# A change to a kernel

A Trainium2 kernel in Tile for eight cores. Each change is traced through the code before it is run; then its result is given, and at the end why.

## The inputs

From the reference program:

~~~python
kernel_name = 'mk_sandwich_d1_jaxref_r8_5a1ea3'
~~~

The reference program's inputs, by name, type and shape, before any split over the cores:

~~~text
L0_attn_x: bfloat16 [8, 512, 128]
L0_attn_ln_gamma: bfloat16 [128]
L0_attn_ln_beta: bfloat16 [128]
L0_attn_w_qkv: bfloat16 [128, 3072]
L0_attn_w_out: bfloat16 [1024, 128]
L0_ffn_centroids: bfloat16 [8, 128]
L0_ffn_ln_g: bfloat16 [8, 128]
L0_ffn_ln_b: bfloat16 [8, 128]
L0_ffn_w1: bfloat16 [8, 512, 128]
L0_ffn_b1: bfloat16 [8, 512]
L0_ffn_w2: bfloat16 [8, 128, 512]
L0_ffn_b2: bfloat16 [8, 128]
~~~

## The kernel

This version passes the check below.

~~~python
import numpy as np
import ml_dtypes
from concourse import bass, mybir
from concourse.masks import make_identity
BF = mybir.dt.bfloat16
F32 = mybir.dt.float32
U32 = mybir.dt.uint32
ALU = mybir.AluOpType
ACTF = mybir.ActivationFunctionType
AX = mybir.AxisListType
EPS = 1e-5
def input_shard_spec():
    return {"L0_attn_x": (("core_a", "core_b", "hbm"), None, None)}
def _rope_tables():
    inv = 1.0 / 10000.0 ** (np.arange(0, 64, 2, dtype=np.float64) / 64)
    c = np.arange(512)
    tok = (c % 128) * 4 + c // 128
    pos = np.maximum(tok - 1, 0)
    ang = inv[:, None] * pos[None, :]
    cos, sin = np.cos(ang), np.sin(ang)
    cosb = np.concatenate([cos] * 4, 0)
    sinb = np.concatenate([-sin, sin, -sin, sin], 0)
    cosn = np.stack([cos, cos], 1).reshape(64, 512)
    sinn = np.stack([sin, -sin], 1).reshape(64, 512)
    two = lambda a: np.concatenate([a, a], 0)
    return np.stack([cosb, sinb, two(cosn), two(sinn)], 1).astype(ml_dtypes.bfloat16)
NDT = 6
NW2 = 14
NWARM = 9
def kernel(tc, ins, outs):
    nc = tc.nc
    E = mybir.EngineType
    x, out = ins["L0_attn_x"], outs[0]
    wqkv_d, wout_d = ins["L0_attn_w_qkv"], ins["L0_attn_w_out"]
    trig_d = nc.inline_tensor(_rope_tables(), name="trig_tab")
    ident_d = nc.inline_tensor(np.eye(128).astype(ml_dtypes.bfloat16), name="ident_tab")
    with (
        tc.sbuf_pool(name="const", bufs=1) as cp,
        tc.sbuf_pool(name="work", bufs=1) as wp,
        tc.sbuf_pool(name="rot", bufs=3) as rp,
        tc.psum_pool(name="psc", bufs=3) as psc,
        tc.psum_pool(name="pg", bufs=2) as pg,
        tc.manual_schedule(engines={E.PE, E.Activation, E.DVE, E.Pool, E.SP}),
    ):
        x_sb = cp.tile([128, 4, 128], BF, name="x_sb")
        wqkv = cp.tile([128, 3072], BF, name="wqkv")
        ident = cp.tile([128, 128], BF, name="ident")
        ident32 = cp.tile([128, 128], F32, name="ident32")
        gam = cp.tile([128, 2], BF, name="gam")
        trig = cp.tile([128, 4, 512], BF, name="trig")
        wout = cp.tile([128, 8, 128], BF, name="wout")
        w1T = cp.tile([128, 1, 4096], BF, name="w1T")
        w2T = cp.tile([128, 4, 1024], BF, name="w2T")
        b1T = cp.tile([128, 1, 32], BF, name="b1T")
        lng = cp.tile([128, 2, 8], BF, name="lng")
        centT = cp.tile([128, 8], BF, name="centT")
        centF = cp.tile([128, 8], F32, name="centF")
        centC = cp.tile([128, 8], F32, name="centC")
        cmat = cp.tile([128, 128], F32, name="cmat")
        b1f = cp.tile([128, 32], F32, name="b1f")
        lngf = cp.tile([128, 2, 8], F32, name="lngf")
        b2 = cp.tile([8, 128], BF, name="b2")
        nc.sync.dma_start(out=x_sb[:], in_=x[0].rearrange("(p t) d -> p t d", t=4))
        nc.scalar.dma_start(out=ident[:], in_=ident_d[:])
        with nc.allow_non_contiguous_dma(reason="small columns"):
            nc.scalar.dma_start(out=gam[:, 0:1], in_=ins["L0_attn_ln_gamma"].rearrange("(p o) -> p o", o=1))
            nc.scalar.dma_start(out=gam[:, 1:2], in_=ins["L0_attn_ln_beta"].rearrange("(p o) -> p o", o=1))
        nc.scalar.dma_start(out=wqkv[:, 0:1024], in_=wqkv_d[:, 0:1024])
        nc.sync.dma_start(out=wqkv[:, 1024:2048], in_=wqkv_d[:, 1024:2048])
        nc.sync.dma_start(out=trig[:], in_=trig_d[:])
        nc.sync.dma_start(out=wqkv[:, 2048:3072], in_=wqkv_d[:, 2048:3072])
        nc.sync.dma_start(out=wout[:], in_=wout_d.rearrange("(g p) d -> p g d", p=128))
        with nc.allow_non_contiguous_dma(reason="small columns"):
            nc.sync.dma_start(out=lng[:, 0, :], in_=ins["L0_ffn_ln_g"].rearrange("e d -> d e"))
            nc.sync.dma_start(out=lng[:, 1, :], in_=ins["L0_ffn_ln_b"].rearrange("e d -> d e"))
            nc.sync.dma_start(out=centT[:], in_=ins["L0_ffn_centroids"].rearrange("e d -> d e"))
        nc.sync.dma_start(out=b2[:], in_=ins["L0_ffn_b2"][:, :])
        nc.sync.dma_start_transpose(out=b1T[:], in_=ins["L0_ffn_b1"].rearrange("e (g p) -> (e g) p", p=128))
        nc.sync.dma_start_transpose(out=w1T[:], in_=ins["L0_ffn_w1"].rearrange("e f d -> (e f) d"))
        nc.sync.dma_start_transpose(out=w2T[:], in_=ins["L0_ffn_w2"].rearrange("e d f -> (e d) f"))
        mhalf = cp.tile([128, 4], F32, name="mhalf")
        nc.gpsimd.memset(mhalf[:], -0.5)
        V1 = wp.tile([128, 4, 16, 65], BF, name="V1")
        nc.gpsimd.memset(V1[:, :, :, 64:65], 1.0)
        rank = cp.tile([128, 4, 8], F32, name="rank")
        for e in range(8):
            nc.gpsimd.memset(rank[:, :, e:e + 1], 8.0 - e)
        H = [slice(0, 2), slice(2, 4)]
        def rsqrt(dst, src):
            n = src.shape[1]
            nc.gpsimd.tensor_tensor(out=dst, in0=src, in1=mhalf[:, 0:n], op=ALU.pow)
        def new4(name):
            return wp.tile([128, 4], F32, name=name)
        def stats(src, st, mv, ts):
            for t in ts:
                nc.vector.bn_stats(out=st[:, t, :], in_=src[:, t, :])
            for t in ts:
                nc.vector.bn_aggr(out=mv[:, t, :], in_=st[:, t, :])
        def stat_tiles(name):
            return wp.tile([128, 4, 6], F32, name=f"st_{name}"), wp.tile([128, 4, 2], F32, name=f"mv_{name}")
        warm = cp.tile([128, 512], BF, name="warm")
        nc.vector.memset(warm[:], 0.0)
        pw = psc.tile([128, 512], F32, name="sc")
        for _ in range(NWARM):
            nc.tensor.matmul(pw[:], lhsT=warm[:, 0:128], rhs=warm[:], start=True, stop=True)
        st0, mv0 = stat_tiles("x")
        v0, r0 = new4("v0"), new4("r0")
        for h in range(2):
            stats(x_sb, st0, mv0, (2 * h, 2 * h + 1))
            nc.vector.tensor_scalar(out=v0[:, H[h]], in0=mv0[:, H[h], 1], scalar1=1.0 + EPS, scalar2=EPS * EPS, op0=ALU.mult, op1=ALU.add)
            rsqrt(r0[:, H[h]], v0[:, H[h]])
        xh = wp.tile([128, 4, 128], BF, name="xh")
        gamf = wp.tile([128, 2], F32, name="gamf")
        nc.vector.tensor_copy(out=gamf[:], in_=gam[:])
        xnT = wp.tile([128, 512], BF, name="xnT")
        for h in range(2):
            pT = pg.tile([128, 256], BF, name="g")
            for j in range(2):
                t = 2 * h + j
                nc.vector.tensor_scalar(out=xh[:, t, :], in0=x_sb[:, t, :], scalar1=mv0[:, t, 0:1], scalar2=r0[:, t:t + 1], op0=ALU.subtract, op1=ALU.mult)
                nc.tensor.transpose(pT[:, j * 128:(j + 1) * 128], xh[:, t, :], ident[:])
            if h == 0:
                nc.scalar.activation(out=xnT[:, 0:256], in_=pT[:], func=ACTF.Identity, scale=gamf[:, 0:1], bias=gamf[:, 1:2])
            else:
                nc.vector.tensor_scalar(out=xnT[:, 256:512], in0=pT[:], scalar1=gamf[:, 0:1], scalar2=gamf[:, 1:2], op0=ALU.mult, op1=ALU.add)
        nc.gpsimd.tensor_copy(out=ident32[:], in_=ident[:])
        nc.gpsimd.tensor_scalar(out=cmat[:], in0=ident[:], scalar1=-1.0 / 128, scalar2=None, op0=ALU.add)
        QK = wp.tile([128, 2, 8, 512], BF, name="QK")
        wperm = wp.tile([128, 2, 8, 128], BF, name="wperm")
        def mk_wperm(hp, n):
            for s in range(2):
                src = wqkv[:, s * 1024 + hp * 128: s * 1024 + (hp + n) * 128].rearrange("p (h two i) -> p h i two", two=2, i=32)
                dst = wperm[:, s, hp:hp + n, :].rearrange("p g (h i two) -> p (g h) i two", h=2, two=2)
                nc.gpsimd.tensor_copy(out=dst, in_=src)
        def proj_pe(hp, s):
            w = wqkv[:, s * 1024 + hp * 128: s * 1024 + (hp + 1) * 128]
            wr = w.rearrange("p (h two i) -> p h two i", h=2, two=2)
            p = psc.tile([128, 2, 512], F32, name="sc")
            nc.tensor.matmul(p[:, 0, :], lhsT=w, rhs=xnT[:], start=True, stop=True)
            for h in range(2):
                for hf in range(2):
                    o = h * 64 + hf * 32
                    nc.tensor.matmul(p[o:o + 32, 1, :], lhsT=wr[:, h, 1 - hf, :], rhs=xnT[:], start=True, stop=True)
            ab = rp.tile([128, 2, 512], BF, name="ropeab")
            nc.vector.tensor_tensor(out=ab[:], in0=p[:], in1=trig[:, 0:2, :], op=ALU.mult)
            eng = nc.vector if hp == 0 and s == 1 else nc.gpsimd
            eng.tensor_tensor(out=QK[:, s, hp, :], in0=ab[:, 0, :], in1=ab[:, 1, :], op=ALU.add)
        AU = {}
        def proj_u(hp, s):
            u = rp.tile([128, 512], BF, name="ru", bufs=4)
            us = rp.tile([128, 512], BF, name="rus", bufs=4)
            p = pg.tile([128, 512], F32, name="g")
            nc.tensor.matmul(p[:], lhsT=wperm[:, s, hp, :], rhs=xnT[:], start=True, stop=True)
            nc.vector.tensor_tensor(out=u[:], in0=p[:], in1=trig[:, 3, :], op=ALU.mult)
            for b in range(2):
                nc.sync.dma_start(out=us[b:128:2], in_=u[1 - b:128:2])
            AU[hp, s] = (us, p)
        def proj_a(hp, s):
            us, p = AU[hp, s]
            a = rp.tile([128, 512], BF, name="ra", bufs=4)
            nc.vector.tensor_tensor(out=a[:], in0=p[:], in1=trig[:, 2, :], op=ALU.mult)
            nc.gpsimd.tensor_tensor(out=QK[:, s, hp, :], in0=a[:], in1=us[:], op=ALU.add)
        def proj_dma(hp, s):
            if hp < 8:
                proj_u(hp, s)
                proj_a(hp, s)
        def proj_v(half, g):
            p = psc.tile([128, 2, 512], F32, name="sc")
            for j in range(2):
                t = g * 2 + j
                nc.tensor.matmul(p[:, j, :], lhsT=xnT[:, t * 128:(t + 1) * 128], rhs=wqkv[:, 2048 + half * 512: 2560 + half * 512], start=True, stop=True)
            nc.scalar.copy(out=V1[:, g * 2:g * 2 + 2, half * 8:(half + 1) * 8, 0:64], in_=p[:].rearrange("p t (h d) -> p t h d", d=64))
        O = wp.tile([128, 8, 4, 128], BF, name="O")
        OT = wp.tile([128, 8, 4, 128], BF, name="OT")
        P = {}
        def scores(hp, kt):
            if kt == 0:
                P[hp] = wp.tile([128, 4, 2, 512], BF, name="P", bufs=3)
            s = psc.tile([128, 2, 512], F32, name="sc")
            for h in range(2):
                nc.tensor.matmul(s[:, h, :], lhsT=QK[h * 64:(h + 1) * 64, 1, hp, kt * 128:(kt + 1) * 128], rhs=QK[h * 64:(h + 1) * 64, 0, hp, :], start=True, stop=True)
            nc.scalar.activation(out=P[hp][:, kt], in_=s[:], func=ACTF.Exp, scale=0.125)
        def av_mm(hp, h):
            o = pg.tile([128, 4, 65], F32, name="g")
            for qt in range(4):
                for kt in range(4):
                    nc.tensor.matmul(o[:, qt, :], lhsT=P[hp][:, kt, h, qt * 128:(qt + 1) * 128], rhs=V1[:, kt, hp * 2 + h, :], start=kt == 0, stop=kt == 3)
            return o
        def av_out(hp, h, o):
            rs = rp.tile([128, 4, 1], F32, name="rs")
            nc.vector.reciprocal(out=rs[:], in_=o[:, :, 64:65])
            nc.vector.tensor_tensor(out=O[:, hp, :, h * 64:(h + 1) * 64], in0=o[:, :, 0:64], in1=rs[:].to_broadcast([128, 4, 64]), op=ALU.mult)
        def av(hp):
            for h in range(2):
                av_out(hp, h, av_mm(hp, h))
        def otrans_pe(hp):
            p = pg.tile([128, 4, 128], BF, name="g")
            for qt in range(4):
                nc.tensor.transpose(p[:, qt, :], O[:, hp, qt, :], ident[:])
            nc.vector.tensor_copy(out=OT[:, hp], in_=p[:])
        def otrans_dma(hp):
            nc.sync.dma_start_transpose(out=OT[:, hp], in_=O[:, hp].rearrange("p a b -> p (a b)"))
        def av1(hp, h):
            av_out(hp, h, av_mm(hp, h))
        P7 = wp.tile([128, 2, 2, 2, 2, 256], BF, name="P7")
        def scores7(half, g):
            s = psc.tile([128, 2, 2, 256], F32, name="sc")
            for k in range(2):
                kt = 2 * g + k
                for h in range(2):
                    nc.tensor.matmul(s[:, h, k, :], lhsT=QK[h * 64:(h + 1) * 64, 1, 7, kt * 128:(kt + 1) * 128], rhs=QK[h * 64:(h + 1) * 64, 0, 7, half * 256:(half + 1) * 256], start=True, stop=True)
            nc.scalar.activation(out=P7[:, half, g], in_=s[:], func=ACTF.Exp, scale=0.125)
        def sc(hp, i):
            if hp < 7:
                scores(hp, i)
            else:
                scores7(i // 2, i % 2)
        mk_wperm(2, 1)
        proj_pe(0, 0)
        proj_v(0, 0)
        proj_pe(0, 1)
        proj_v(0, 1)
        mk_wperm(3, 1)
        mk_wperm(4, 4)
        proj_u(2, 0)
        proj_u(2, 1)
        sc(0, 0)
        proj_pe(1, 0)
        sc(0, 1)
        proj_pe(1, 1)
        proj_a(2, 0)
        proj_a(2, 1)
        sc(0, 2)
        proj_v(1, 0)
        sc(0, 3)
        proj_v(1, 1)
        proj_dma(3, 0)
        for hp in range(1, 8):
            sc(hp, 0)
            sc(hp, 1)
            proj_dma(hp + 2, 1)
            av1(hp - 1, 0)
            sc(hp, 2)
            sc(hp, 3)
            proj_dma(hp + 3, 0)
            av1(hp - 1, 1)
            if hp - 1 < NDT:
                otrans_dma(hp - 1)
            if hp == 4:
                nc.gpsimd.tensor_copy(out=lngf[:], in_=lng[:])
                nc.gpsimd.tensor_copy(out=b1f[:], in_=b1T[:, 0, :])
                nc.gpsimd.tensor_copy(out=centF[:], in_=centT[:])
        att = [None, None]
        def outproj(hp, half):
            if hp == 0:
                att[half] = psc.tile([128, 2, 128], F32, name="sc")
            for j in range(2):
                nc.tensor.matmul(att[half][:, j, :], lhsT=OT[:, hp, 2 * half + j, :], rhs=wout[:, hp, :], start=hp == 0 and j == 0, stop=hp == 7 and j == 1, skip_group_check=True)
        def av7_mm(half):
            o = pg.tile([128, 2, 2, 65], F32, name="g")
            for h in range(2):
                for j in range(2):
                    for kt in range(4):
                        nc.tensor.matmul(o[:, h, j, :], lhsT=P7[:, half, kt // 2, h, kt % 2, j * 128:(j + 1) * 128], rhs=V1[:, kt, 14 + h, :], start=kt == 0, stop=kt == 3)
            return o
        def av7_out(half, o):
            rs = rp.tile([128, 2, 2, 1], F32, name="rs")
            nc.vector.reciprocal(out=rs[:], in_=o[:, :, :, 64:65])
            nc.vector.tensor_tensor(out=O[:, 7, 2 * half:2 * half + 2, :].rearrange("p j (h d) -> p h j d", h=2), in0=o[:, :, :, 0:64], in1=rs[:].to_broadcast([128, 2, 2, 64]), op=ALU.mult)
        def otrans7(half):
            p = pg.tile([128, 2, 128], BF, name="g")
            for j in range(2):
                nc.tensor.transpose(p[:, j, :], O[:, 7, 2 * half + j, :], ident[:])
            nc.vector.tensor_copy(out=OT[:, 7, 2 * half:2 * half + 2, :], in_=p[:])
        def keep_warm(n):
            pw = psc.tile([128, 512], F32, name="sc")
            for _ in range(n):
                nc.tensor.matmul(pw[:], lhsT=warm[:, 0:128], rhs=warm[:], start=True, stop=True)
        sta, mva = stat_tiles("a")
        st1, mv1 = stat_tiles("1")
        va, ra, v1, v1e, rh, rz, cc1 = (new4(n) for n in ("va", "ra", "v1", "v1e", "rh", "rz", "cc1"))
        x1p = wp.tile([128, 4, 128], F32, name="x1p")
        zh = wp.tile([128, 4, 128], BF, name="zh")
        z = wp.tile([128, 4, 128], F32, name="z")
        zT = wp.tile([128, 512], BF, name="zT")
        def stats2(src, st, mv, h, off):
            for t in (2 * h, 2 * h + 1):
                nc.vector.bn_stats(out=st[:, t, :], in_=src[:, t - off, :])
            for t in (2 * h, 2 * h + 1):
                nc.vector.bn_aggr(out=mv[:, t, :], in_=st[:, t, :])
        def ln_att(h):
            stats2(att[h], sta, mva, h, 2 * h)
            nc.vector.tensor_scalar(out=va[:, H[h]], in0=mva[:, H[h], 1], scalar1=EPS, scalar2=None, op0=ALU.add)
            rsqrt(ra[:, H[h]], va[:, H[h]])
        def resid(h):
            for t in (2 * h, 2 * h + 1):
                nc.vector.scalar_tensor_tensor(out=x1p[:, t, :], in0=att[h][:, t - 2 * h, :], scalar=ra[:, t:t + 1], in1=x_sb[:, t, :], op0=ALU.mult, op1=ALU.add)
            stats2(x1p, st1, mv1, h, 0)
            nc.vector.tensor_scalar(out=v1[:, H[h]], in0=mv1[:, H[h], 1], scalar1=1.0 + EPS, scalar2=EPS * EPS, op0=ALU.mult, op1=ALU.add)
            rsqrt(rh[:, H[h]], v1[:, H[h]])
            if h == 0:
                nc.vector.tensor_scalar(out=negm1[:, H[h]], in0=mv1[:, H[h], 0], scalar1=-1.0, scalar2=None, op0=ALU.mult)
                nc.gpsimd.tensor_tensor(out=nb1[:, H[h]], in0=rh[:, H[h]], in1=negm1[:, H[h]], op=ALU.mult)
        negm1, nb1 = new4("negm1"), new4("nb1")
        zP = []
        def ztrans(h):
            pT = pg.tile([128, 256], BF, name="g")
            for t in (2 * h, 2 * h + 1):
                if h == 0:
                    nc.scalar.activation(out=zh[:, t, :], in_=x1p[:, t, :], func=ACTF.Identity, scale=rh[:, t:t + 1], bias=nb1[:, t:t + 1])
                else:
                    nc.vector.tensor_scalar(out=zh[:, t, :], in0=x1p[:, t, :], scalar1=mv1[:, t, 0:1], scalar2=rh[:, t:t + 1], op0=ALU.subtract, op1=ALU.mult)
                nc.tensor.transpose(pT[:, (t % 2) * 128:(t % 2 + 1) * 128], zh[:, t, :], ident[:])
            zP.append(pT)
        o7a = av7_mm(0)
        av7_out(0, o7a)
        for hp in range(6):
            outproj(hp, 0)
        otrans_pe(6)
        for hp in range(2):
            outproj(hp, 1)
        o7b = av7_mm(1)
        otrans7(0)
        av7_out(1, o7b)
        for hp in range(2, 6):
            outproj(hp, 1)
        outproj(6, 0)
        outproj(7, 0)
        outproj(6, 1)
        ln_att(0)
        otrans7(1)
        outproj(7, 1)
        cen_p = psc.tile([128, 8], F32, name="sc")
        nc.tensor.matmul(cen_p[:], lhsT=cmat[:], rhs=centF[:], start=True, stop=True)
        nc.scalar.copy(out=centC[:], in_=cen_p[:])
        keep_warm(NW2)
        ln_att(1)
        resid(0)
        resid(1)
        xT32 = wp.tile([128, 512], F32, name="xT32")
        px = psc.tile([128, 512], F32, name="sc")
        for t in range(4):
            nc.tensor.transpose(px[:, t * 128:(t + 1) * 128], x1p[:, t, :], ident32[:])
        ztrans(0)
        nc.scalar.copy(out=xT32[:], in_=px[:])
        ztrans(1)
        keep_warm(3)
        HIN = {}
        def mk_hin(e, eng):
            hi = wp.tile([128, 512], BF, name="hin", bufs=4)
            eng.tensor_scalar(out=hi[:], in0=zT[:], scalar1=lngf[:, 0, e:e + 1], scalar2=lngf[:, 1, e:e + 1], op0=ALU.mult, op1=ALU.add)
            HIN[e] = hi
        HH = {}
        L1P = {}
        def l1(e, f):
            if f == 0:
                HH[e] = wp.tile([128, 4, 512], BF, name="h", bufs=3)
            pt = psc.tile([128, 512], F32, name="sc")
            p = pt[:]
            c = e * 4 + f
            nc.tensor.matmul(p, lhsT=w1T[:, 0, c * 128:(c + 1) * 128], rhs=HIN[e][:], start=True, stop=True)
            if (f == 3 and e < 7) or (f == 1 and (e % 2 or e == 0)):
                nc.vector.tensor_scalar(out=HH[e][:, f, :], in0=p, scalar1=b1f[:, c:c + 1], scalar2=0.0, op0=ALU.add, op1=ALU.max)
            else:
                nc.scalar.activation(out=HH[e][:, f, :], in_=p, func=ACTF.Relu, bias=b1f[:, c:c + 1])
        Y = {}
        def l2(e, t):
            if t == 0:
                Y[e] = pg.tile([128, 4, 128], F32, name="g")
            for f in range(4):
                nc.tensor.matmul(Y[e][:, t, :], lhsT=HH[e][:, f, t * 128:(t + 1) * 128], rhs=w2T[:, f, e * 128:(e + 1) * 128], start=f == 0, stop=f == 3)
        hi0 = wp.tile([128, 512], BF, name="hin", bufs=4)
        nc.scalar.activation(out=hi0[:, 0:256], in_=zP[0][:], func=ACTF.Identity, scale=lngf[:, 0, 0:1], bias=lngf[:, 1, 0:1])
        nc.vector.tensor_scalar(out=hi0[:, 256:512], in0=zP[1][:], scalar1=lngf[:, 0, 0:1], scalar2=lngf[:, 1, 0:1], op0=ALU.mult, op1=ALU.add)
        HIN[0] = hi0
        hi1 = wp.tile([128, 512], BF, name="hin", bufs=4)
        for h in range(2):
            nc.vector.tensor_scalar(out=hi1[:, h * 256:(h + 1) * 256], in0=zP[h][:], scalar1=lngf[:, 0, 1:2], scalar2=lngf[:, 1, 1:2], op0=ALU.mult, op1=ALU.add)
        HIN[1] = hi1
        l1(0, 0)
        l1(0, 1)
        for h in range(2):
            nc.scalar.copy(out=zT[:, h * 256:(h + 1) * 256], in_=zP[h][:])
        l1(0, 2)
        l1(0, 3)
        nc.vector.tensor_scalar(out=v1e[:], in0=mv1[:, :, 1], scalar1=EPS, scalar2=None, op0=ALU.add)
        aff_p = psc.tile([128, 4, 8], F32, name="sc")
        for t in range(4):
            nc.tensor.matmul(aff_p[:, t, :], lhsT=xT32[:, t * 128:(t + 1) * 128], rhs=centC[:], start=True, stop=True)
        amax, kmax, alpha = new4("amax"), new4("kmax"), new4("alpha")
        oh = wp.tile([128, 4, 8], F32, name="oh")
        ohb = wp.tile([128, 4, 8], F32, name="ohb")
        ohh = wp.tile([128, 4, 8], BF, name="ohh")
        ysel = wp.tile([128, 4, 128], F32, name="ysel")
        nc.vector.tensor_reduce(out=amax[:], in_=aff_p[:], axis=AX.X, op=ALU.max)
        nc.vector.tensor_tensor(out=oh[:], in0=aff_p[:], in1=amax[:].unsqueeze(2).to_broadcast([128, 4, 8]), op=ALU.is_equal)
        nc.vector.tensor_tensor(out=oh[:], in0=oh[:], in1=rank[:], op=ALU.mult)
        nc.vector.tensor_reduce(out=kmax[:], in_=oh[:], axis=AX.X, op=ALU.max)
        nc.vector.tensor_tensor(out=ohb[:], in0=oh[:], in1=kmax[:].unsqueeze(2).to_broadcast([128, 4, 8]), op=ALU.is_equal)
        mk_hin(2, nc.gpsimd)
        rsqrt(rz[:], v1e[:])
        mk_hin(3, nc.gpsimd)
        for f in range(4):
            l1(1, f)
            l2(0, f)
        nc.vector.tensor_copy(out=ysel[:], in_=Y[0][:])
        nc.vector.tensor_copy(out=ohh[:], in_=ohb[:])
        nc.vector.tensor_tensor(out=amax[:], in0=amax[:], in1=rz[:], op=ALU.mult)
        nc.scalar.activation(out=alpha[:], in_=amax[:], func=ACTF.Tanh, scale=0.5)
        nc.vector.tensor_scalar(out=alpha[:], in0=alpha[:], scalar1=0.5, scalar2=0.5, op0=ALU.mult, op1=ALU.add)
        for t in range(4):
            nc.gpsimd.tensor_scalar(out=z[:, t, :], in0=x1p[:, t, :], scalar1=mv1[:, t, 0:1], scalar2=rz[:, t:t + 1], op0=ALU.subtract, op1=ALU.mult)
        zb = wp.tile([128, 4, 128], F32, name="zb")
        x1c = wp.tile([128, 4, 128], F32, name="x1c")
        ohT = wp.tile([8, 512], BF, name="ohT")
        fo = wp.tile([128, 4, 128], F32, name="fo")
        am6, am7 = new4("am6"), new4("am7")
        stf, mvf = stat_tiles("f")
        vf, rf = new4("vf"), new4("rf")
        def select(e, ts, y):
            nc.vector.copy_predicated(ysel[:, ts, :], ohb[:, ts, e:e + 1].bitcast(U32).to_broadcast([128, ts.stop - ts.start, 128]), y)
        for e in range(1, 6):
            for f in range(4):
                l1(e + 1, f)
                l2(e, f)
            select(e, slice(0, 4), Y[e][:])
            if e + 3 < 8:
                mk_hin(e + 3, nc.gpsimd)
            if e == 2:
                pb = psc.tile([128, 512], BF, name="sc")
                for t in range(4):
                    nc.tensor.transpose(pb[0:8, t * 128:(t + 1) * 128], ohh[:, t, :], ident[:])
                nc.scalar.copy(out=ohT[:], in_=pb[0:8, :])
            if e == 4:
                nc.gpsimd.tensor_tensor(out=am7[:], in0=alpha[:], in1=ohb[:, :, 7], op=ALU.mult)
                nc.gpsimd.tensor_tensor(out=am6[:], in0=alpha[:], in1=am7[:], op=ALU.subtract)
            if e == 3:
                b2p = psc.tile([128, 4, 128], F32, name="sc")
                for t in range(4):
                    nc.tensor.matmul(b2p[:, t, :], lhsT=ohT[:, t * 128:(t + 1) * 128], rhs=b2[:], start=True, stop=True)
                for t in range(4):
                    nc.vector.scalar_tensor_tensor(out=zb[:, t, :], in0=b2p[:, t, :], scalar=alpha[:, t:t + 1], in1=z[:, t, :], op0=ALU.mult, op1=ALU.add)
                nc.gpsimd.tensor_tensor(out=cc1[:], in0=mva[:, :, 0], in1=ra[:], op=ALU.mult)
                for t in range(4):
                    nc.gpsimd.tensor_scalar(out=x1c[:, t, :], in0=x1p[:, t, :], scalar1=cc1[:, t:t + 1], scalar2=None, op0=ALU.subtract)
        Yh = {}
        def l2h(e, h):
            y = pg.tile([128, 2, 128], F32, name="g")
            for j in range(2):
                t = 2 * h + j
                for f in range(4):
                    nc.tensor.matmul(y[:, j, :], lhsT=HH[e][:, f, t * 128:(t + 1) * 128], rhs=w2T[:, f, e * 128:(e + 1) * 128], start=f == 0, stop=f == 3)
            Yh[e, h] = y
        negm = new4("negm")
        fc = wp.tile([128, 4, 128], F32, name="fc")
        every = [wp.tile([128, 8, 2, 128], BF, name=f"every{h}") for h in range(2)]
        mine = [wp.tile([128, 2, 128], BF, name=f"mine{h}") for h in range(2)]
        outv = out.rearrange("r (p t) d -> p r t d", t=4)
        def final_stats(h):
            for t in (2 * h, 2 * h + 1):
                nc.vector.scalar_tensor_tensor(out=fo[:, t, :], in0=Yh[7, h][:, t - 2 * h, :], scalar=am7[:, t:t + 1], in1=zb[:, t, :], op0=ALU.mult, op1=ALU.add)
            stats2(fo, stf, mvf, h, 0)
            nc.vector.tensor_scalar(out=vf[:, H[h]], in0=mvf[:, H[h], 1], scalar1=EPS, scalar2=None, op0=ALU.add)
            rsqrt(rf[:, H[h]], vf[:, H[h]])
            nc.vector.tensor_scalar(out=negm[:, H[h]], in0=mvf[:, H[h], 0], scalar1=-1.0, scalar2=None, op0=ALU.mult)
            for t in (2 * h, 2 * h + 1):
                nc.scalar.activation(out=fc[:, t, :], in_=fo[:, t, :], func=ACTF.Identity, bias=negm[:, t:t + 1], scale=1.0)
        def final_out(h):
            for t in (2 * h, 2 * h + 1):
                nc.vector.scalar_tensor_tensor(out=mine[h][:, t - 2 * h, :], in0=fc[:, t, :], scalar=rf[:, t:t + 1], in1=x1c[:, t, :], op0=ALU.mult, op1=ALU.add)
        def pre7(h):
            select(6, H[h], Yh[6, h][:])
            for t in (2 * h, 2 * h + 1):
                nc.vector.scalar_tensor_tensor(out=zb[:, t, :], in0=ysel[:, t, :], scalar=am6[:, t:t + 1], in1=zb[:, t, :], op0=ALU.mult, op1=ALU.add)
        l1(7, 0)
        l1(7, 1)
        l2h(6, 0)
        l1(7, 2)
        l1(7, 3)
        l2h(6, 1)
        pre7(0)
        pre7(1)
        l2h(7, 0)
        l2h(7, 1)
        with tc.collective(replica_groups=[list(range(8))], shared_outs=[every[0][:], every[1][:]], sems=2) as cc:
            final_stats(0)
            final_out(0)
            inc0 = cc.remote_dma_broadcast_einops(every[0][:].rearrange("p r t d -> p r (t d)"), mine[0][:].rearrange("p t d -> p (t d)"), remote_sem=cc.sems[0], repeat="R p f -> S p R f")
            final_stats(1)
            final_out(1)
            inc1 = cc.remote_dma_broadcast_einops(every[1][:].rearrange("p r t d -> p r (t d)"), mine[1][:].rearrange("p t d -> p (t d)"), remote_sem=cc.sems[1], repeat="R p f -> S p R f")
            cc.wait_inc(cc.sems[0], inc0, acquire=[every[0][:]])
            cc.wait_inc(cc.sems[1], inc1, acquire=[every[1][:]])
        for h in range(2):
            nc.sync.dma_start(out=outv[:, :, 2 * h:2 * h + 2, :], in_=every[h][:])
~~~

## The check

Each version is built for the chip and then run in the instruction-level simulator with its race detector on. The run must end, and the outputs must be finite and agree with the reference within bounds. A version can fail by a data race, a semaphore race, a deadlock, NaN or inf, wrong values, a read of memory that it has not written, or a refusal by the build. The simulator fills memory that was never written with NaN and refuses most reads of bytes that still belong to an earlier tile. Tile gives a tile its slot at its first write; tiles of one tag take their slots in the order in which the code first writes them, while other ready work may be reordered; a deadlock over slots is found when the kernel is built. The race detector takes semaphore waits and drains, with what follows from them, as order. Queue order serves between TensorE's matmuls and transposes, except in the row-tile case below; on another engine it does not order a compute instruction's write after an earlier compute instruction's read, whatever the distance. It also counts as data races, when nothing orders them, two engines on one PSUM bank and 32-partition quadrant, reads included; two matmuls from different row tiles of one tiling mode into one bank and quadrant; and two Pool instructions in which different Q7 cores both read or both write the same 16 partitions, the cores being counted from each operand's start partition. A wait on an engine's compute instruction covers its earlier compute instructions. Most reads of SBUF or PSUM bytes last written under another tensor's name are refused, padding included.

## Change 1, to the kernel above

~~~diff
--- before.py
+++ after.py
@@ -27,6 +27,8 @@
 NDT = 6
 NW2 = 14
 NWARM = 9
+RS_MAX = 1e25
+RS_MIN = 1e-30
 def kernel(tc, ins, outs):
     nc = tc.nc
     E = mybir.EngineType
@@ -80,6 +82,10 @@
         nc.sync.dma_start_transpose(out=w2T[:], in_=ins["L0_ffn_w2"].rearrange("e d f -> (e d) f"))
         mhalf = cp.tile([128, 4], F32, name="mhalf")
         nc.gpsimd.memset(mhalf[:], -0.5)
+        onesf = cp.tile([128, 1], F32, name="onesf")
+        nc.gpsimd.memset(onesf[:], 1.0)
+        ext = wp.tile([128, 4], F32, name="ext")
+        badi = wp.tile([1, 1], mybir.dt.int32, name="badi")
         V1 = wp.tile([128, 4, 16, 65], BF, name="V1")
         nc.gpsimd.memset(V1[:, :, :, 64:65], 1.0)
         rank = cp.tile([128, 4, 8], F32, name="rank")
@@ -186,10 +192,11 @@
                 for kt in range(4):
                     nc.tensor.matmul(o[:, qt, :], lhsT=P[hp][:, kt, h, qt * 128:(qt + 1) * 128], rhs=V1[:, kt, hp * 2 + h, :], start=kt == 0, stop=kt == 3)
             return o
+        RS = wp.tile([128, 16, 4, 1], F32, name="RS")
         def av_out(hp, h, o):
-            rs = rp.tile([128, 4, 1], F32, name="rs")
-            nc.vector.reciprocal(out=rs[:], in_=o[:, :, 64:65])
-            nc.vector.tensor_tensor(out=O[:, hp, :, h * 64:(h + 1) * 64], in0=o[:, :, 0:64], in1=rs[:].to_broadcast([128, 4, 64]), op=ALU.mult)
+            rs = RS[:, hp * 2 + h]
+            nc.vector.reciprocal(out=rs, in_=o[:, :, 64:65])
+            nc.vector.tensor_tensor(out=O[:, hp, :, h * 64:(h + 1) * 64], in0=o[:, :, 0:64], in1=rs.to_broadcast([128, 4, 64]), op=ALU.mult)
         def av(hp):
             for h in range(2):
                 av_out(hp, h, av_mm(hp, h))
@@ -264,9 +271,9 @@
                         nc.tensor.matmul(o[:, h, j, :], lhsT=P7[:, half, kt // 2, h, kt % 2, j * 128:(j + 1) * 128], rhs=V1[:, kt, 14 + h, :], start=kt == 0, stop=kt == 3)
             return o
         def av7_out(half, o):
-            rs = rp.tile([128, 2, 2, 1], F32, name="rs")
-            nc.vector.reciprocal(out=rs[:], in_=o[:, :, :, 64:65])
-            nc.vector.tensor_tensor(out=O[:, 7, 2 * half:2 * half + 2, :].rearrange("p j (h d) -> p h j d", h=2), in0=o[:, :, :, 0:64], in1=rs[:].to_broadcast([128, 2, 2, 64]), op=ALU.mult)
+            rs = RS[:, 14:16, 2 * half:2 * half + 2]
+            nc.vector.reciprocal(out=rs, in_=o[:, :, :, 64:65])
+            nc.vector.tensor_tensor(out=O[:, 7, 2 * half:2 * half + 2, :].rearrange("p j (h d) -> p h j d", h=2), in0=o[:, :, :, 0:64], in1=rs.to_broadcast([128, 2, 2, 64]), op=ALU.mult)
         def otrans7(half):
             p = pg.tile([128, 2, 128], BF, name="g")
             for j in range(2):
@@ -302,7 +309,6 @@
                 nc.vector.tensor_scalar(out=negm1[:, H[h]], in0=mv1[:, H[h], 0], scalar1=-1.0, scalar2=None, op0=ALU.mult)
                 nc.gpsimd.tensor_tensor(out=nb1[:, H[h]], in0=rh[:, H[h]], in1=negm1[:, H[h]], op=ALU.mult)
         negm1, nb1 = new4("negm1"), new4("nb1")
-        zP = []
         def ztrans(h):
             pT = pg.tile([128, 256], BF, name="g")
             for t in (2 * h, 2 * h + 1):
@@ -311,7 +317,7 @@
                 else:
                     nc.vector.tensor_scalar(out=zh[:, t, :], in0=x1p[:, t, :], scalar1=mv1[:, t, 0:1], scalar2=rh[:, t:t + 1], op0=ALU.subtract, op1=ALU.mult)
                 nc.tensor.transpose(pT[:, (t % 2) * 128:(t % 2 + 1) * 128], zh[:, t, :], ident[:])
-            zP.append(pT)
+            return pT
         o7a = av7_mm(0)
         av7_out(0, o7a)
         for hp in range(6):
@@ -329,22 +335,75 @@
         outproj(6, 1)
         ln_att(0)
         otrans7(1)
+        nc.vector.tensor_reduce(out=ext[:, 0:1], in_=RS[:].rearrange("p a b o -> p (a b o)"), axis=AX.X, op=ALU.max)
+        nc.vector.tensor_reduce(out=ext[:, 1:2], in_=RS[:].rearrange("p a b o -> p (a b o)"), axis=AX.X, op=ALU.min)
+        nc.gpsimd.tensor_scalar(out=ext[:, 2:3], in0=ext[:, 0:1], scalar1=RS_MAX, scalar2=None, op0=ALU.is_gt)
+        nc.gpsimd.tensor_scalar(out=ext[:, 3:4], in0=ext[:, 1:2], scalar1=RS_MIN, scalar2=None, op0=ALU.is_lt)
+        nc.gpsimd.tensor_tensor(out=ext[:, 2:3], in0=ext[:, 2:3], in1=ext[:, 3:4], op=ALU.max)
         outproj(7, 1)
         cen_p = psc.tile([128, 8], F32, name="sc")
         nc.tensor.matmul(cen_p[:], lhsT=cmat[:], rhs=centF[:], start=True, stop=True)
         nc.scalar.copy(out=centC[:], in_=cen_p[:])
-        keep_warm(NW2)
+        keep_warm(7)
+        bad_p = psc.tile([1, 1], F32, name="sc")
+        nc.tensor.matmul(bad_p[:], lhsT=ext[:, 2:3], rhs=onesf[:], start=True, stop=True)
+        nc.scalar.copy(out=badi[:], in_=bad_p[:])
+        bad = nc.values_load(badi[0:1, 0:1], min_val=0, max_val=128)
+        keep_warm(NW2 - 7)
         ln_att(1)
         resid(0)
         resid(1)
         xT32 = wp.tile([128, 512], F32, name="xT32")
-        px = psc.tile([128, 512], F32, name="sc")
-        for t in range(4):
-            nc.tensor.transpose(px[:, t * 128:(t + 1) * 128], x1p[:, t, :], ident32[:])
-        ztrans(0)
-        nc.scalar.copy(out=xT32[:], in_=px[:])
-        ztrans(1)
-        keep_warm(3)
+        hi0 = wp.tile([128, 512], BF, name="hin", bufs=4)
+        hi1 = wp.tile([128, 512], BF, name="hin", bufs=4)
+        def to_rows(warm_mm):
+            px = psc.tile([128, 512], F32, name="sc")
+            for t in range(4):
+                nc.tensor.transpose(px[:, t * 128:(t + 1) * 128], x1p[:, t, :], ident32[:])
+            z0 = ztrans(0)
+            nc.scalar.copy(out=xT32[:], in_=px[:])
+            z1 = ztrans(1)
+            if warm_mm:
+                keep_warm(warm_mm)
+            nc.scalar.activation(out=hi0[:, 0:256], in_=z0[:], func=ACTF.Identity, scale=lngf[:, 0, 0:1], bias=lngf[:, 1, 0:1])
+            nc.vector.tensor_scalar(out=hi0[:, 256:512], in0=z1[:], scalar1=lngf[:, 0, 0:1], scalar2=lngf[:, 1, 0:1], op0=ALU.mult, op1=ALU.add)
+            for h, zp in enumerate((z0, z1)):
+                nc.vector.tensor_scalar(out=hi1[:, h * 256:(h + 1) * 256], in0=zp[:], scalar1=lngf[:, 0, 1:2], scalar2=lngf[:, 1, 1:2], op0=ALU.mult, op1=ALU.add)
+                nc.scalar.copy(out=zT[:, h * 256:(h + 1) * 256], in_=zp[:])
+        to_rows(3)
+        with tc.If(bad != 0, preferred_fallthrough_block=False):
+            with tc.For_i(0, 8, 1) as ip:
+                for h in range(2):
+                    hs = slice(h * 64, (h + 1) * 64)
+                    for qt in range(4):
+                        sq = psc.tile([128, 512], F32, name="sc")
+                        nc.tensor.matmul(sq[:], lhsT=QK[hs, 0, bass.ds(ip, 1), qt * 128:(qt + 1) * 128].rearrange("p o q -> p (o q)"), rhs=QK[hs, 1, bass.ds(ip, 1), :].rearrange("p o k -> p (o k)"), start=True, stop=True)
+                        mx = rp.tile([128, 1], F32, name="mx")
+                        nc.vector.tensor_reduce(out=mx[:], in_=sq[:], axis=AX.X, op=ALU.max)
+                        nm = rp.tile([128, 1], F32, name="nm")
+                        nc.vector.tensor_scalar(out=nm[:], in0=mx[:], scalar1=-0.125, scalar2=None, op0=ALU.mult)
+                        pq = rp.tile([128, 4, 128], BF, name="pq")
+                        nc.scalar.activation(out=pq[:].rearrange("p a b -> p (a b)"), in_=sq[:], func=ACTF.Exp, scale=0.125, bias=nm[:])
+                        pt = pg.tile([128, 4, 128], BF, name="g")
+                        for kt in range(4):
+                            nc.tensor.transpose(pt[:, kt, :], pq[:, kt, :], ident[:])
+                        ps = rp.tile([128, 4, 128], BF, name="ps")
+                        nc.scalar.copy(out=ps[:], in_=pt[:])
+                        o = pg.tile([128, 65], F32, name="g")
+                        for kt in range(4):
+                            nc.tensor.matmul(o[:], lhsT=ps[:, kt, :], rhs=V1[:, kt, bass.ds(ip * 2 + h, 1), :].rearrange("p o d -> p (o d)"), start=kt == 0, stop=kt == 3)
+                        rs = rp.tile([128, 1], F32, name="rsq")
+                        nc.vector.reciprocal(out=rs[:], in_=o[:, 64:65])
+                        nc.vector.tensor_scalar(out=O[:, bass.ds(ip, 1), qt, hs].rearrange("p o d -> p (o d)"), in0=o[:, 0:64], scalar1=rs[:], scalar2=None, op0=ALU.mult)
+            for hp in range(8):
+                otrans_pe(hp)
+            for half in range(2):
+                for hp in range(8):
+                    outproj(hp, half)
+                ln_att(half)
+            for half in range(2):
+                resid(half)
+            to_rows(0)
         HIN = {}
         def mk_hin(e, eng):
             hi = wp.tile([128, 512], BF, name="hin", bufs=4)
@@ -369,18 +428,10 @@
                 Y[e] = pg.tile([128, 4, 128], F32, name="g")
             for f in range(4):
                 nc.tensor.matmul(Y[e][:, t, :], lhsT=HH[e][:, f, t * 128:(t + 1) * 128], rhs=w2T[:, f, e * 128:(e + 1) * 128], start=f == 0, stop=f == 3)
-        hi0 = wp.tile([128, 512], BF, name="hin", bufs=4)
-        nc.scalar.activation(out=hi0[:, 0:256], in_=zP[0][:], func=ACTF.Identity, scale=lngf[:, 0, 0:1], bias=lngf[:, 1, 0:1])
-        nc.vector.tensor_scalar(out=hi0[:, 256:512], in0=zP[1][:], scalar1=lngf[:, 0, 0:1], scalar2=lngf[:, 1, 0:1], op0=ALU.mult, op1=ALU.add)
         HIN[0] = hi0
-        hi1 = wp.tile([128, 512], BF, name="hin", bufs=4)
-        for h in range(2):
-            nc.vector.tensor_scalar(out=hi1[:, h * 256:(h + 1) * 256], in0=zP[h][:], scalar1=lngf[:, 0, 1:2], scalar2=lngf[:, 1, 1:2], op0=ALU.mult, op1=ALU.add)
         HIN[1] = hi1
         l1(0, 0)
         l1(0, 1)
-        for h in range(2):
-            nc.scalar.copy(out=zT[:, h * 256:(h + 1) * 256], in_=zP[h][:])
         l1(0, 2)
         l1(0, 3)
         nc.vector.tensor_scalar(out=v1e[:], in0=mv1[:, :, 1], scalar1=EPS, scalar2=None, op0=ALU.add)
~~~

### Trace

1. Hunks in order.
 - Constants `RS_MAX = 1e25` and `RS_MIN = 1e-30`.
 - New SBUF tiles: `onesf` [128,1] F32 with a Pool memset, `ext` [128,4] F32, `badi` [1,1] int32.
 - `RS` [128,16,4,1] F32 replaces the rotating `rs` in `av_out` and `av7_out`.
 - `zP` goes; `ztrans` returns its PSUM tile.
 - Range test after `otrans7(1)`: two DVE reduces and three Pool ops on `ext`.
 - `keep_warm(NW2)` becomes 7 + 7 around a `bad_p` matmul (tag `sc`), an ACT copy to `badi`, and `values_load`.
 - `to_rows` gathers the px, z, hi0, hi1 and zT work; called with 3, then again inside `tc.If`.
 - The `tc.If` body holds a `tc.For_i` of 8 trips recomputing attention, then transposes, outproj, LN and residual.
 - The old hi0/hi1/zT lines after `l2` are removed.

2. RS indexing. `rs = RS[:, hp * 2 + h]` is [128,4,1], matching `o[:, :, 64:65]`, and `to_broadcast([128, 4, 64])` widens the unit dim as before. The loop `for hp in range(1, 8)` calls `av1(hp-1, 0)` and `av1(hp-1, 1)`: first trip rows 0 and 1, trip 4 rows 6 and 7, last trip rows 12 and 13. `RS[:, 14:16, 2 * half:2 * half + 2]` is [128,2,2,1] over (h, j), the same order as `o[:, :, :, 64:65]`. Half 0 fills t=0,1 and half 1 fills t=2,3 of rows 14 and 15.
 Are all 64 columns written before the reduce? 14·4 + 2·2·2 = 64, and `av7_out(1, o7b)` stands before `otrans7(1)`, which precedes the reduces on DVE. No NaN from unwritten bytes. The same-engine dependence of the reduce on the reciprocals is tracked through the tile's access history.

3. The `ext` chain. DVE writes columns 0 and 1. Pool reads column 0 into 2 and column 1 into 3, then takes the max of 2 and 3 into 2. All operands are SBUF and start at partition 0, so each Q7 core reads and writes only its own 16 partitions. The in-place max names identical bytes for in0 and out. GpSimd touches no PSUM here. Column 2 is complete when PE reads it; the Pool-to-PE order is a RAW dependence that gets a semaphore.
 What values? Sums of 512 exponentials at ordinary scores give reciprocals around 1e-3, far inside 1e-30..1e25. The score inputs themselves are not printed; but the base passes without max subtraction, so its sums are finite. A flag of 0 is therefore expected.

4. `bad_p`. `lhsT=ext[:, 2:3]` is [128,1] F32, rhs `onesf` is [128,1] F32, and the output is [1,1]; the matmul is `lhsT.T @ rhs`, a count from 0 to 128. Both operands are F32, as for `cmat` and `centF`. `onesf` is written by a Pool memset at the start. The copy to `badi` is ACT reading PSUM and writing int32 in SBUF, so the 4-byte PSUM write rule is not involved. 0.0 casts to 0, inside `min_val=0, max_val=128`.

5. Slots of `sc` (3 slots of two banks). `att[0]` and `att[1]` hold two; the third goes cen_p, pw, bad_p, pw in turn. Could `bad_p` wait on something that waits on it? pw's accessors are seven matmuls only, already issued on PE. The second pw waits for the ACT copy of `bad_p`. That copy follows the `centC` copy on ACT, which follows cen_p. No loop.
 Does `values_load` on every engine close a cycle? DVE order: ln_att(0), otrans7(1) copy, reduces, load, ln_att(1). Pool: rsqrt of ln_att(0), three ext ops, load. PE: outproj(7,1), cen_p, seven warm matmuls, bad_p, load. ACT: centC, badi, load. Each load waits for badi, whose sources all precede every load. Closed.

6. `to_rows(3)`. px needs one `sc` slot, and att[0] and att[1] hold only two of the three. z0 and z1 take both `pg` slots; their readers are the hi0, hi1 and zT lines that follow directly, all inside the function. `o7b` and the otrans7 tiles were read earlier.
 Does ScalarE meet VectorE on one bank? hi1 on DVE and the zT copy on ACT read the same z bank. The Trainium skill's page on PSUM counts reads against reads as a collision, so an order is needed; Tile's bank tracking serialises two engines within a tensor, and both lines name the same `zp`. The zT copy now precedes `l1(0, 0)` on ACT: later work waits a little, no value changes. `lngf` was written on Pool at hp == 4; `zT` exists before `to_rows`. `zP` has no user left.

7. Tag `hin`, bufs=4: hi0 and hi1 are first written in `to_rows(3)`, then `mk_hin(2)` and `mk_hin(3)` take the last two, and `mk_hin(4)` takes hi0's after l1(0,·). hi0 is written again inside the If, before any l1 reads, and its release depends on all accessors. Order unchanged.

8. The If body, flag 0. It is skipped, so what must hold is that it builds and that skipping is consistent. PSUM on entry: z0, z1, px and both att tiles have their last readers before it, so nothing outside pins a slot.
 Inside, trip ip=0, h=0, qt=0: sq in `sc`, pt and o in the two `g` slots; next qt, pt waits for the `ps` copy of the earlier pt. ip=4 is alike. Last trip ip=7, h=1: V1 index 7·2+1 = 15, within 16; QK and O index 7, within 8.
 After it, att[0], att[1] and px use three `sc` slots, z0 and z1 two `g` slots. No tile made inside outlives it: z0 and z1 are locals, and the att tiles are last read by `resid`.

9. Is the fallback body sound if taken? sq is queries by keys, K=64 on hs. The maximum is over the free dim, `nm` = -0.125·mx, exp with bias, transposes give keys by queries per kt, and the V1 product gives column 64 as the sum. h=0 and h=1 use different row tiles, but each sq is one matmul, and a slot is reused only after ACT and DVE have read it. O is rewritten, `otrans_pe` refills OT, and the first `outproj` with hp 0, j 0 starts each bank's group. `ln_att`, `resid` and `to_rows(0)` rewrite mva, ra, x1p, mv1, rh, xT32, hi0, hi1 and zT, all read later outside. No collective stands inside, so cores that branch differently still meet at `tc.collective`.

10. Do dynamic operands build? `QK[hs, 0, bass.ds(ip, 1), ...]` puts the register offset in a free dim; partitions stay static at 0 or 64. The rearrange merges a dim of size 1. Whether the builder accepts an If with a nested For_i under `manual_schedule`, with `preferred_fallthrough_block`, is not printed; nothing shown rejects it.

11. Space. Added: RS 256 B, pq and ps 3·1024 B each, small columns; about 6.5 KiB per partition. The main terms (const about 33 KiB, work about 123 KiB, rot about 24 KiB with pq and ps) come to around 180 KiB against about 208. PSUM remains 6 + 2 banks.

12. Weighing. No fault emerged in values, slots or order. The riskiest new access is the register load of `badi` on all engines feeding the branch; it closes by the single ACT write `nc.scalar.copy(out=badi[:], in_=bad_p[:])` placed before every load with no source behind one. What remains is builder acceptance of the dynamic block. The forecast is a pass.

Verdict before the run: it passes the check (chance of passing: 74 in 100).

### Result

The version was refused by the build.

~~~text
AssertionError: tensor_tensor on nc.gpsimd: max with in0 dt.float32, in1 dt.float32 and out dt.float32 has no Pool-engine datapath: with a floating-point out the Pool engine runs only pow, or add, subtract and mult on floating-point inputs (neuron-cc: NCC_IBIR766 "the Pool engine only supports pow/add/subtract/mult for float TensorTensor", or NCC_IXCG966 / NCC_IXCG083 when in0 is a 32- or 64-bit integer); use nc.vector.tensor_tensor
~~~

## Trying a fix

The message refuses a `tensor_tensor` on `nc.gpsimd` with op max and float32 for in0, in1 and out: with a floating-point output, Pool runs only pow, add, subtract and mult. The change adds one such line, the third Pool operation on `ext`, which joins columns 2 and 3 by `op=ALU.max`. The other printed `nc.gpsimd.tensor_tensor` lines use pow, add, mult or subtract; the two comparisons before it are `tensor_scalar` and were not what the message names. One repair is to supply the same 0 or 1 per partition on an engine that has this max. VectorE has it, and the message names it. An add on Pool would build, but partitions with both flags would give 2, so the count could reach 256, past `max_val=128`.

~~~diff
--- before.py
+++ after.py
@@ -340,5 +340,5 @@
         nc.gpsimd.tensor_scalar(out=ext[:, 2:3], in0=ext[:, 0:1], scalar1=RS_MAX, scalar2=None, op0=ALU.is_gt)
         nc.gpsimd.tensor_scalar(out=ext[:, 3:4], in0=ext[:, 1:2], scalar1=RS_MIN, scalar2=None, op0=ALU.is_lt)
-        nc.gpsimd.tensor_tensor(out=ext[:, 2:3], in0=ext[:, 2:3], in1=ext[:, 3:4], op=ALU.max)
+        nc.vector.tensor_tensor(out=ext[:, 2:3], in0=ext[:, 2:3], in1=ext[:, 3:4], op=ALU.max)
         outproj(7, 1)
         cen_p = psc.tile([128, 8], F32, name="sc")
~~~

VectorE takes the float32 max, both inputs starting at partition 0. It now waits for the two Pool comparisons, which wait only for the earlier reduces and Pool work, so no cycle forms. The matmul into `bad_p` waits for the new writer. No space is added. The refusal may have hidden a second one: `values_load`, the `tc.If` with a nested `tc.For_i`, and the dynamic slices are still unbuilt. That is the main risk. Chance of passing: 70 in 100.

The patched version was refused by the build.

~~~text
       AssertionError: matmul with a register-addressed operand needs every operand at partition 0; lhsT starts at partition 64
~~~

### A second try, on top of the first

The refusal of max on Pool is gone; the first cause and patch were right, and it hid another fault. The message refuses a matmul that has a register-addressed operand and an `lhsT` starting at partition 64. In the `tc.For_i` body the `sq` matmul takes `QK[hs, 0, bass.ds(ip, 1), ...]` and `QK[hs, 1, bass.ds(ip, 1), :]`. With h = 0, `hs` starts at 0; with h = 1 it is 64 to 127. The other dynamic matmul reads `V1` over all partitions, with `ps` and `o` also at 0. One repair is to take the register out of the `sq` operands: one VectorE copy per trip moves the head pair's Q and K, all 128 partitions from 0, into a fixed tile, and both heads' matmuls read that tile.

~~~diff
--- before.py
+++ after.py
@@ -374,9 +374,11 @@
         with tc.If(bad != 0, preferred_fallthrough_block=False):
             with tc.For_i(0, 8, 1) as ip:
+                qkp = rp.tile([128, 2, 512], BF, name="qkp", bufs=1)
+                nc.vector.tensor_copy(out=qkp[:], in_=QK[:, :, bass.ds(ip, 1), :].rearrange("p s o k -> p s (o k)"))
                 for h in range(2):
                     hs = slice(h * 64, (h + 1) * 64)
                     for qt in range(4):
                         sq = psc.tile([128, 512], F32, name="sc")
-                        nc.tensor.matmul(sq[:], lhsT=QK[hs, 0, bass.ds(ip, 1), qt * 128:(qt + 1) * 128].rearrange("p o q -> p (o q)"), rhs=QK[hs, 1, bass.ds(ip, 1), :].rearrange("p o k -> p (o k)"), start=True, stop=True)
+                        nc.tensor.matmul(sq[:], lhsT=qkp[hs, 0, qt * 128:(qt + 1) * 128], rhs=qkp[hs, 1, :], start=True, stop=True)
                         mx = rp.tile([128, 1], F32, name="mx")
                         nc.vector.tensor_reduce(out=mx[:], in_=sq[:], axis=AX.X, op=ALU.max)
~~~

Both operands of the `sq` matmul now have fixed addresses, as in `scores`, where a start at partition 64 already builds. The copy's register offset stays in a free dimension. The new tile costs 2 KiB per partition, bringing the total to about 182 KiB of 208. It is written once per trip and read by eight matmuls. The dynamic `V1` read, the dynamic `O` write and the scheduling of the branch are still unproven, so a third refusal remains possible. Chance of passing: 68 in 100.

The patched version passed the check.

The run confirms that the build accepts both edits together and that the check's run agrees with the reference; the patched version was not run on a chip. It does not show that the branch was taken, so the fallback's values are unproven. Both refusals are cured. The max on VectorE adds a direct wait for Pool's comparisons, but VectorE already depended on them before `ln_att(1)` through its load of `badi`. Each trip's copy into `qkp` follows the previous trip's score matmuls in any case, since the default back edge of `tc.For_i` is a full barrier.

## Why change 1 failed

Two rules decide the case, each from a refusal by the build. A Pool `tensor_tensor` with a floating-point output has no max. A matmul with any register-addressed operand needs every operand at partition 0. Both are tests on the form of an instruction, so the flag's value does not matter: the arm of a branch is built even when it would be skipped.

The kernel before the change met neither. Its Pool two-tensor operations stayed within the four allowed ones. Its score matmuls in `scores` and `scores7` do start at partition 64 for h = 1, but their head pair is a Python number, so their addresses are fixed. The fallback kept that partition split and brought in a register for the head pair.

On a chip. The build refuses this version, so no program exists and nothing reaches a chip.

The trace in hindsight. Step 3 went wrong. It tested the `ext` chain for memory, start partition and Q7 cores ("GpSimd touches no PSUM here") and then took "the max of 2 and 3 into 2" as given. Whether Pool has that op for those dtypes was not asked.

The kernel's own lines gave a warning: the other printed `nc.gpsimd.tensor_tensor` lines use pow, add, subtract or mult, and the printed max operations outside this line are on VectorE. That pattern suggests a check but does not prove the rule; the Trainium skill's GPSIMD reference even names max among the elementwise work that GPSIMD does more slowly than VectorE, without refusing it.

Step 10 held the second fault in its hands. It wrote that "partitions stay static at 0 or 64" and took a static start to be enough, where 64 beside a register offset is what the build refuses. Its worry went instead to the If, the nested For_i and `preferred_fallthrough_block`, which the build accepts in the patched version. The `V1` operand with its register offset, at partition 0, is accepted there too.

Step 9 has a slip that did not decide the case: it lists `rh` among the tiles "all read later outside", but only `resid` and `ztrans` read `rh`, and neither is called after the branch. Step 12's forecast of a pass was false. It rested on "No fault emerged in values, slots or order", a list that leaves out which engine may run which op and which operand forms an instruction allows. It did name builder acceptance of the dynamic block as what remained. The space total of step 11 decided nothing.

To carry over. When a change adds a two-tensor op on `nc.gpsimd`, check the ALU op against the Pool list for the operand dtypes: with a floating-point output only pow, add, subtract and mult are built, so a float max there is refused. When it gives a matmul a register offset, check that every operand starts at partition 0; otherwise copy the slice to a fixed tile first.
